# Moving the layer-1 and layer-4 bias sums in place into PSUM, dropping their SBUF staging tiles, and cutting the low-part weight split into pieces

A Trainium2 kernel in raw Bass, reviewed for correctness before it was run.

## The reference

~~~python
import numpy as np
import jax
import jax.numpy as jnp
def _softmax(x, axis=-1):
    return jax.nn.softmax(x, axis=axis)
def _gelu(x):
    return jax.nn.gelu(x, approximate=True)
def _silu(x):
    return jax.nn.silu(x)
def _sigmoid(x):
    return jax.nn.sigmoid(x)
def _layernorm(x, axis=-1, eps=1e-05):
    m = jnp.mean(x, axis=axis, keepdims=True)
    v = jnp.var(x, axis=axis, keepdims=True)
    return (x - m) / jnp.sqrt(v + eps)
def _scatter_add(tgt, idx, src, axis=0):
    return tgt.at[idx].add(src)
def _segment_sum(src, seg, n):
    return jax.ops.segment_sum(src, seg, n)
kernel_name = 'mk_rec_standalone_d1_rec_r8_6c65bb'
def setup_inputs(seed: int=0):
    np.random.seed(seed)
    _w = jnp.asarray
    def _rec_inputs():
        import jax
        import jax.numpy as jnp
        _rk = jax.random.key(seed)
        r_dense_x = -0.00338568 + 1.0005 * jax.random.normal(jax.random.fold_in(_rk, 1), (512, 13), jnp.float32)
        r_cat_idx = jnp.stack([jax.random.randint(jax.random.fold_in(jax.random.fold_in(_rk, 2), 0), (512,), 2, 12500, jnp.int32), jax.random.randint(jax.random.fold_in(jax.random.fold_in(_rk, 2), 1), (512,), 1, 99999, jnp.int32), jax.random.randint(jax.random.fold_in(jax.random.fold_in(_rk, 2), 2), (512,), 0, 12500, jnp.int32), jax.random.randint(jax.random.fold_in(jax.random.fold_in(_rk, 2), 3), (512,), 5, 12500, jnp.int32), jax.random.randint(jax.random.fold_in(jax.random.fold_in(_rk, 2), 4), (512,), 20, 99993, jnp.int32), jax.random.randint(jax.random.fold_in(jax.random.fold_in(_rk, 2), 5), (512,), 0, 99993, jnp.int32), jax.random.randint(jax.random.fold_in(jax.random.fold_in(_rk, 2), 6), (512,), 2, 99999, jnp.int32), jax.random.randint(jax.random.fold_in(jax.random.fold_in(_rk, 2), 7), (512,), 2, 99995, jnp.int32), jax.random.randint(jax.random.fold_in(jax.random.fold_in(_rk, 2), 8), (512,), 0, 99999, jnp.int32), jax.random.randint(jax.random.fold_in(jax.random.fold_in(_rk, 2), 9), (512,), 2, 99986, jnp.int32), jax.random.randint(jax.random.fold_in(jax.random.fold_in(_rk, 2), 10), (512,), 4, 99999, jnp.int32), jax.random.randint(jax.random.fold_in(jax.random.fold_in(_rk, 2), 11), (512,), 15, 99999, jnp.int32), jax.random.randint(jax.random.fold_in(jax.random.fold_in(_rk, 2), 12), (512,), 0, 99989, jnp.int32), jax.random.randint(jax.random.fold_in(jax.random.fold_in(_rk, 2), 13), (512,), 5, 99990, jnp.int32), jax.random.randint(jax.random.fold_in(jax.random.fold_in(_rk, 2), 14), (512,), 2, 99996, jnp.int32), jax.random.randint(jax.random.fold_in(jax.random.fold_in(_rk, 2), 15), (512,), 3, 99994, jnp.int32), jax.random.randint(jax.random.fold_in(jax.random.fold_in(_rk, 2), 16), (512,), 0, 99998, jnp.int32), jax.random.randint(jax.random.fold_in(jax.random.fold_in(_rk, 2), 17), (512,), 13, 99998, jnp.int32), jax.random.randint(jax.random.fold_in(jax.random.fold_in(_rk, 2), 18), (512,), 10, 12498, jnp.int32), jax.random.randint(jax.random.fold_in(jax.random.fold_in(_rk, 2), 19), (512,), 0, 99999, jnp.int32), jax.random.randint(jax.random.fold_in(jax.random.fold_in(_rk, 2), 20), (512,), 0, 99995, jnp.int32), jax.random.randint(jax.random.fold_in(jax.random.fold_in(_rk, 2), 21), (512,), 1, 99998, jnp.int32), jax.random.randint(jax.random.fold_in(jax.random.fold_in(_rk, 2), 22), (512,), 1, 99997, jnp.int32), jax.random.randint(jax.random.fold_in(jax.random.fold_in(_rk, 2), 23), (512,), 2, 99989, jnp.int32), jax.random.randint(jax.random.fold_in(jax.random.fold_in(_rk, 2), 24), (512,), 6, 12500, jnp.int32), jax.random.randint(jax.random.fold_in(jax.random.fold_in(_rk, 2), 25), (512,), 2, 99995, jnp.int32)], axis=1)
        return (r_dense_x, r_cat_idx)
    r_dense_x, r_cat_idx = _rec_inputs()
    def _L0_rec_setup():
        import jax, jax.numpy as jnp
        import numpy as np
        N_CAT, N_CONT, E, VOCAB = (26, 13, 128, 12500)
        B = 2048
        DENSE_DIMS = [512, 256]
        TOP_DIMS = [1024, 1024, 512, 256]
        N_PAIRS = (N_CAT + 1) * N_CAT // 2
        TOP_IN = N_PAIRS + E
        def _dense_params(key, dims):
            Ws, bs, ks = ([], [], jax.random.split(key, len(dims) - 1))
            for i, k in enumerate(ks):
                fan_in, fan_out = (dims[i], dims[i + 1])
                Ws.append(jax.random.normal(k, (fan_in, fan_out), jnp.float32) / np.sqrt(fan_in).astype(np.float32))
                bs.append(jnp.zeros((fan_out,), jnp.float32))
            return (Ws, bs)
        key = jax.random.key(seed)
        k_x, k_i, k_e, k_b, k_t = jax.random.split(key, 5)
        dense_x = jax.random.normal(k_x, (B, N_CONT), jnp.float32)
        cat_idx = jax.random.randint(k_i, (B, N_CAT), 0, VOCAB, jnp.int64)
        emb_table = jax.random.normal(k_e, (N_CAT, VOCAB, E), jnp.float32) * 0.01
        (Wd1, Wd2, Wdf), (bd1, bd2, bdf) = _dense_params(k_b, [N_CONT] + DENSE_DIMS + [E])
        (Wt1, Wt2, Wt3, Wt4, Wo), (bt1, bt2, bt3, bt4, bo) = _dense_params(k_t, [TOP_IN] + TOP_DIMS + [1])
        return dict(dense_x=dense_x, cat_idx=cat_idx, emb_table=emb_table, Wd1=Wd1, bd1=bd1, Wd2=Wd2, bd2=bd2, Wdf=Wdf, bdf=bdf, Wt1=Wt1, bt1=bt1, Wt2=Wt2, bt2=bt2, Wt3=Wt3, bt3=bt3, Wt4=Wt4, bt4=bt4, Wo=Wo, bo=bo)
    _L0_rec_all = _L0_rec_setup()
    _L0_rec_in = {k: v for k, v in _L0_rec_all.items() if k in ('emb_table', 'Wd1', 'bd1', 'Wd2', 'bd2', 'Wdf', 'bdf', 'Wt1', 'bt1', 'Wt2', 'bt2', 'Wt3', 'bt3', 'Wt4', 'bt4', 'Wo', 'bo')}
    del _L0_rec_all
    return {'r_dense_x': r_dense_x, 'r_cat_idx': r_cat_idx, 'L0_rec_emb_table': _L0_rec_in['emb_table'], 'L0_rec_Wd1': _L0_rec_in['Wd1'], 'L0_rec_bd1': _L0_rec_in['bd1'], 'L0_rec_Wd2': _L0_rec_in['Wd2'], 'L0_rec_bd2': _L0_rec_in['bd2'], 'L0_rec_Wdf': _L0_rec_in['Wdf'], 'L0_rec_bdf': _L0_rec_in['bdf'], 'L0_rec_Wt1': _L0_rec_in['Wt1'], 'L0_rec_bt1': _L0_rec_in['bt1'], 'L0_rec_Wt2': _L0_rec_in['Wt2'], 'L0_rec_bt2': _L0_rec_in['bt2'], 'L0_rec_Wt3': _L0_rec_in['Wt3'], 'L0_rec_bt3': _L0_rec_in['bt3'], 'L0_rec_Wt4': _L0_rec_in['Wt4'], 'L0_rec_bt4': _L0_rec_in['bt4'], 'L0_rec_Wo': _L0_rec_in['Wo'], 'L0_rec_bo': _L0_rec_in['bo']}
def reference(r_dense_x, r_cat_idx, L0_rec_emb_table, L0_rec_Wd1, L0_rec_bd1, L0_rec_Wd2, L0_rec_bd2, L0_rec_Wdf, L0_rec_bdf, L0_rec_Wt1, L0_rec_bt1, L0_rec_Wt2, L0_rec_bt2, L0_rec_Wt3, L0_rec_bt3, L0_rec_Wt4, L0_rec_bt4, L0_rec_Wo, L0_rec_bo):
    import jax
    import jax.numpy as jnp
    def _L0_rec_ref(dense_x, cat_idx, emb_table, Wd1, bd1, Wd2, bd2, Wdf, bdf, Wt1, bt1, Wt2, bt2, Wt3, bt3, Wt4, bt4, Wo, bo):
        import jax, jax.numpy as jnp
        import numpy as np
        N_CAT, N_CONT, E, VOCAB = (26, 13, 128, 12500)
        B = 2048
        DENSE_DIMS = [512, 256]
        TOP_DIMS = [1024, 1024, 512, 256]
        N_PAIRS = (N_CAT + 1) * N_CAT // 2
        TOP_IN = N_PAIRS + E
        def _dense_params(key, dims):
            Ws, bs, ks = ([], [], jax.random.split(key, len(dims) - 1))
            for i, k in enumerate(ks):
                fan_in, fan_out = (dims[i], dims[i + 1])
                Ws.append(jax.random.normal(k, (fan_in, fan_out), jnp.float32) / np.sqrt(fan_in).astype(np.float32))
                bs.append(jnp.zeros((fan_out,), jnp.float32))
            return (Ws, bs)
        fm = emb_table[jnp.arange(N_CAT)[None, :], cat_idx]
        h = jax.nn.relu(dense_x @ Wd1 + bd1)
        h = jax.nn.relu(h @ Wd2 + bd2)
        dense = jax.nn.relu(h @ Wdf + bdf)
        Z = jnp.concatenate([fm, dense[:, None, :]], axis=1)
        S = jnp.einsum('bie,bje->bij', Z, Z)
        iu, ju = np.triu_indices(N_CAT + 1, k=1)
        interactions = S[:, iu, ju]
        x = jnp.concatenate([interactions, dense], axis=-1)
        x = jax.nn.relu(x @ Wt1 + bt1)
        x = jax.nn.relu(x @ Wt2 + bt2)
        x = jax.nn.relu(x @ Wt3 + bt3)
        x = jax.nn.relu(x @ Wt4 + bt4)
        return jax.nn.sigmoid(x @ Wo + bo)
    y = _L0_rec_ref(r_dense_x, r_cat_idx, L0_rec_emb_table, L0_rec_Wd1, L0_rec_bd1, L0_rec_Wd2, L0_rec_bd2, L0_rec_Wdf, L0_rec_bdf, L0_rec_Wt1, L0_rec_bt1, L0_rec_Wt2, L0_rec_bt2, L0_rec_Wt3, L0_rec_bt3, L0_rec_Wt4, L0_rec_bt4, L0_rec_Wo, L0_rec_bo)
    return y
_drawn_inputs = setup_inputs
def setup_inputs(seed=0):
    import zlib
    import numpy as np
    out = dict(_drawn_inputs(seed))
    spreads = {'L0_rec_bd1': (0.0, 0.8),
     'L0_rec_bd2': (0.0, 0.8),
     'L0_rec_bdf': (0.0, 0.8),
     'L0_rec_bt1': (0.0, 0.731),
     'L0_rec_bt2': (0.0, 0.285),
     'L0_rec_bt3': (0.0, 0.524),
     'L0_rec_bt4': (0.0, 0.8)}
    factors = {'r_dense_x': 4.758,
     'L0_rec_emb_table': 8.0,
     'L0_rec_Wd1': 5.207,
     'L0_rec_Wd2': 5.439,
     'L0_rec_Wdf': 3.865,
     'L0_rec_Wt1': 4.142,
     'L0_rec_Wt2': 2.74,
     'L0_rec_Wt3': 4.233,
     'L0_rec_Wt4': 3.12,
     'L0_rec_Wo': 4.006}
    for name, (base, spread) in spreads.items():
        noise = np.random.default_rng([zlib.crc32(name.encode()), seed]).standard_normal(out[name].shape)
        drawn = base * np.exp(spread * noise) if base else spread * noise
        out[name] = jnp.asarray(drawn.astype(out[name].dtype))
    for name, factor in factors.items():
        out[name] = (out[name] * factor).astype(out[name].dtype)
    return out
~~~

## The kernel before

This version passed the check below.

~~~python
import concourse.bass as bass
from concourse import mybir
from contextlib import ExitStack
F32 = mybir.dt.float32
F32R = mybir.dt.float32r
I32 = mybir.dt.int32
U32 = mybir.dt.uint32
ALU = mybir.AluOpType
ACT = mybir.ActivationFunctionType
P = 128
N_CAT, N_CONT, E, VOCAB = 26, 13, 128, 12500
BATCH = 512
TILES = BATCH // P
BOT = [N_CONT, 512, 256, E]
NZ = N_CAT + 1
HALF = NZ // 2
PAIRS = NZ * HALF
PAIR_CHUNKS = 3
IC = NZ // PAIR_CHUNKS
PC = IC * HALF
TOP = [PAIRS + E, 1024, 1024, 512, 256]
M1, M2, M3 = (n // P for n in TOP[1:4])
HALF2 = TOP[2] // 2
Q = 4
GROUPS = P // Q
HALF_G = GROUPS // 2
GATHERS = TILES * N_CAT
BLOCK = 13
ZG = 4
Z_BANKS = [(n, min(ZG, N_CAT - n)) for n in range(0, N_CAT, ZG)]
NB = len(Z_BANKS)
SAMPLES = [(n + k) * P // N_CAT for n, k in Z_BANKS]
READY = [0] + [m // Q for m in SAMPLES]
RING = 40
PRODUCTS_2, PRODUCTS_3 = 6 * M1, 3 * M2
AT_2, AT_3 = M1, M1 + PRODUCTS_2
STEPS = {
    2: [("t", 0)], 5: [("g", 0)], 6: [("t", 1)], AT_2 + 4: [("g", 1)], AT_2 + 10: [("t", 2)], AT_2 + 18: [("g", 2)],
    AT_2 + 27: [("t", 3)], AT_2 + 36: [("g", 3)], AT_2 + 42: [("t", 4)], AT_3 + 2: [("g", 4)], AT_3 + 5: [("t", 5)],
    AT_3 + 10: [("t", 6)], AT_3 + 13: [("g", 5)], AT_3 + 15: [("g", 6)],
}
TURN_3, LAYER_4 = 0, 3
TURN_2 = (PRODUCTS_2 // 2 + 6, 6)
SPLIT_3 = (10, 20, 34, 44)
SPLITS = M1 + M2 // 2
COLS = {}
_at = 0
for _name, _n in (("bd1", 4), ("bd2", 2), ("bdf", 1), ("bt1", M1), ("bo", 1)):
    COLS[_name] = _at
    _at += _n
N_SMALL = _at
ROW2, ROW3, ROW4, ROWO = 0, TOP[2], TOP[2] + TOP[3], TOP[2] + TOP[3] + TOP[4]
N_ROWS = ROWO + TOP[4]
def at_least(engine, sem, n):
    if n > 0:
        engine.wait_ge(sem, n)
def build(nc, x_t, cat_idx, emb, small, rows_in, wd1, wd2, wdf, wt1, wt2, wt3, wt4, out):
    ctx = ExitStack()
    with ctx:
        def sb(name, shape, dt=F32, where=ctx):
            return where.enter_context(nc.sbuf_tensor(name, shape, dt))
        def pb(name, shape, dt=F32):
            return ctx.enter_context(nc.psum_tensor(name, shape, dt))
        def sem(name):
            return ctx.enter_context(nc.semaphore(name))
        w1 = sb("w1", [P, PAIR_CHUNKS, TOP[1]])
        w2h = sb("w2h", [P, M1, TOP[2]], F32R)
        w3h = sb("w3h", [P, M2, TOP[3]], F32R)
        with ExitStack() as whole:
            w2 = sb("w2", [P, M1, TOP[2]], where=whole)
            w3 = sb("w3", [P, M2, TOP[3]], where=whole)
        w2l = sb("w2l", [P, M1, TOP[2]], F32R)
        w3l = sb("w3l", [P, M2, TOP[3]], F32R)
        w4 = sb("w4", [P, M3, TOP[4]])
        sm = sb("sm", [P, N_SMALL])
        bc = sb("bc", [P, N_ROWS])
        rows = sb("rows", [P, RING, E])
        zt = sb("zt", [P, GROUPS, Q, 32])
        raw = sb("raw", [P, 2, HALF2])
        xt = sb("xt", [P, PAIR_CHUNKS, P])
        dense_t = sb("dense_t", [P, BATCH])
        pre = sb("pre", [P, TILES, M1, P])
        ident = sb("ident", [P, P])
        row_of = sb("row_of", [P, GATHERS], I32)
        act = sb("act", [P, 2, HALF2])
        a3 = sb("a3", [P, M3, P])
        z4 = sb("z4", [P, 2, TOP[4]])
        logits = sb("logits", [P, TILES])
        probs = sb("probs", [TILES, P])
        table_warm = sb("table_warm", [P, 1])
        with ExitStack() as start:
            xb = sb("xb", [P, NZ + HALF, 32], where=start)
            with ExitStack() as first:
                wdf_sb = sb("wdf_sb", [P, 2, BOT[3]], where=first)
                idx = sb("idx", [P, GATHERS], I32, where=first)
                idx_clip = sb("idx_clip", [P, GATHERS], I32, where=first)
                idx_neg = sb("idx_neg", [P, GATHERS], I32, where=first)
                place = sb("place", [P, BLOCK], I32, where=first)
                of_26 = sb("of_26", [P, 2, BLOCK], I32, where=first)
                base = sb("base", [P, 2, BLOCK], I32, where=first)
            xp = sb("xp", [P, NZ, HALF], where=start)
            sb("gap", [P, 2 * M1 * P - 32 * (NZ + HALF) - PAIRS], where=start)
            w1d = sb("w1d", [P, TOP[1]], where=start)
            wd2_sb = sb("wd2_sb", [P, 4, BOT[2]], where=start)
        a1h = sb("a1h", [P, M1, P], F32R)
        a1l = sb("a1l", [P, M1, P], F32R)
        a2h = sb("a2h", [P, M2, P], F32R)
        a2l = sb("a2l", [P, M2, P], F32R)
        xc = act[:, 0, :][0:N_CONT, :]
        wd1_sb = a3[:].rearrange("p a b -> p (a b)")[0:N_CONT, :]
        flat_pre = pre[:].rearrange("p t m b -> p (t m b)")
        h1 = flat_pre[:, 0:4 * BATCH].rearrange("p (m b) -> p m b", m=4)
        h2 = flat_pre[:, 4 * BATCH:6 * BATCH].rearrange("p (m b) -> p m b", m=2)
        tp = pb("tp", [P, 2, 512])
        ft = pb("ft", [P, 2, 512])
        gp = pb("gp", [P, 2, 512])
        mp = pb("mp", [P, 2, 512])
        idx_in = sem("idx_in")
        bottom_in = sem("bottom_in")
        small_in = sem("small_in")
        wd2_in = sem("wd2_in")
        w1d_in = sem("w1d_in")
        w1_in = [sem(f"w1_in{c}") for c in range(PAIR_CHUNKS)]
        w4_in = sem("w4_in")
        rows_sem = sem("rows_sem")
        w_in = [sem(f"w_in{n}") for n in range(SPLITS)]
        place_made = sem("place_made")
        base_step = sem("base_step")
        ident_made = sem("ident_made")
        zeroed = sem("zeroed")
        idx_step = sem("idx_step")
        gathered = [[sem(f"gathered{p}_{b}") for b in range(NB)] for p in range(2)]
        bot_ready = sem("bot_ready")
        bot_out = sem("bot_out")
        pre_ready = sem("pre_ready")
        pre_out = sem("pre_out")
        w_hi = sem("w_hi")
        w_lo = sem("w_lo")
        ft_ready = sem("ft_ready")
        zt_act = sem("zt_act")
        zt_dve = sem("zt_dve")
        zt_dense = sem("zt_dense")
        gram_ready = sem("gram_ready")
        xb_ready = sem("xb_ready")
        xp_act = sem("xp_act")
        xp_dve = sem("xp_dve")
        pairs_ready = sem("pairs_ready")
        xt_ready = sem("xt_ready")
        l1_ready = sem("l1_ready")
        l1_out = sem("l1_out")
        a1_hi = sem("a1_hi")
        a1_lo = sem("a1_lo")
        l2_ready = sem("l2_ready")
        a2_hi = sem("a2_hi")
        a2_lo = sem("a2_lo")
        l3_ready = sem("l3_ready")
        raw_ready = sem("raw_ready")
        turned = sem("turned")
        a3_ready = sem("a3_ready")
        l4_ready = sem("l4_ready")
        z4_ready = sem("z4_ready")
        logits_ready = sem("logits_ready")
        probs_ready = sem("probs_ready")
        row_ready = sem("row_ready")
        out_done = sem("out_done")
        def bias(name, m):
            return sm[:, COLS[name] + m:COLS[name] + m + 1]
        def sums(n):
            return gp[:, :, 0:HALF_G * NZ].rearrange("p r (k j) -> p j r k", k=HALF_G)[:, 0:n, :, :]
        def pairs_of(i0, n):
            flat = xb[:].rearrange("p a b -> p (a b)")
            return bass.AP(tensor=flat.tensor, offset=flat.offset + 33 * i0 + 32, ap=[list(flat.ap[0]), [33, n], [32, HALF]])
        def bank_pieces(n):
            b = n % NB
            at, end = Z_BANKS[b][0] * P, (Z_BANKS[b][0] + Z_BANKS[b][1]) * P
            first, last = -(-at // N_CAT), end // N_CAT
            samples = zt[:].rearrange("p g q f -> p (g q) f")
            bank = ft[:, n % 2, :]
            pieces = [(samples[:, first:last, 0:N_CAT], bank[:, first * N_CAT - at:last * N_CAT - at].rearrange("p (s f) -> p s f", f=N_CAT))]
            if at % N_CAT:
                pieces.append((samples[:, first - 1, at % N_CAT:N_CAT], bank[:, 0:N_CAT - at % N_CAT]))
            if end % N_CAT:
                pieces.append((samples[:, last, 0:end % N_CAT], bank[:, last * N_CAT - at:end - at]))
            return pieces
        def steps(t, place):
            return STEPS.get(place, ()) if t < TILES - 1 else ()
        def pairs_bank(t):
            return ft[0:PC, NB * (t + 1) % 2, 0:PAIR_CHUNKS * P]
        def split_weights(n):
            if n < M1:
                return [w[:, n, :] for w in (w2, w2h, w2l)]
            k = 2 * (n - M1)
            return [w[:, k:k + 2, :].rearrange("p k n -> p (k n)") for w in (w3, w3h, w3l)]
        block = ctx.enter_context(nc.Block())
        @block.sync
        def _(sp):
            sp.dma_start(idx[:], cat_idx).then_inc(idx_in, 16)
            sp.dma_start(wd1_sb[:], wd1).then_inc(bottom_in, 16)
            sp.dma_start(xc[:], x_t).then_inc(bottom_in, 16)
            sp.dma_start(sm[:], small).then_inc(small_in, 16)
            sp.dma_start(wd2_sb[:], wd2.rearrange("(k p) n -> p k n", p=P)).then_inc(wd2_in, 16)
            sp.wait_ge(idx_step, 4)
            sp.dma_start(wdf_sb[:], wdf.rearrange("(k p) n -> p k n", p=P)).then_inc(wd2_in, 16)
            def load_to_split(n):
                dst = split_weights(n)[0]
                if n < M1:
                    src = wt2[n * P:(n + 1) * P, :]
                else:
                    k = 2 * (n - M1)
                    src = wt3[k * P:(k + 2) * P, :].rearrange("(k p) n -> p k n", p=P)
                    dst = dst.rearrange("p (k n) -> p k n", k=2)
                sp.dma_start(dst, src).then_inc(w_in[n], 16)
            load_to_split(0)
            sp.dma_start(w1d[:], wt1[PAIRS:PAIRS + E, :]).then_inc(w1d_in, 16)
            for n in range(1, M1):
                if n >= 3:
                    sp.wait_ge(w_in[n - 2], 16)
                load_to_split(n)
            for c in range(PAIR_CHUNKS):
                if c < 2:
                    sp.wait_ge(w_in[M1 - 2 + c], 16)
                else:
                    sp.wait_ge(w1_in[0], 16)
                sp.dma_start(w1[0:PC, c, :], wt1[c * PC:(c + 1) * PC, :]).then_inc(w1_in[c], 16)
            sp.wait_ge(gathered[0][NB - 1], 16 * Z_BANKS[NB - 1][1])
            sp.dma_start(bc[:], bass.AP(tensor=rows_in.tensor, offset=rows_in.offset, ap=[[0, P], [1, N_ROWS]])).then_inc(rows_sem, 16)
            for n in range(M1, SPLITS):
                if n >= M1 + 1:
                    at_least(sp, rows_sem if n == M1 + 1 else w_in[n - 2], 16)
                load_to_split(n)
            sp.dma_start(w4[:], wt4.rearrange("(k p) n -> p k n", p=P)).then_inc(w4_in, 16)
            sp.wait_ge(probs_ready, 1)
            sp.dma_start(out.rearrange("(t p) o -> t (p o)", p=P), probs[:]).then_inc(out_done, 16)
            sp.wait_ge(out_done, 16)
        @block.gpsimd
        def _(pool):
            pool.iota(place[:], pattern=[[P, BLOCK]], base=0, channel_multiplier=1).then_inc(place_made, 1)
            pool.memset(ident[:], 0.0).then_inc(ident_made, 1)
            pool.wait_ge(ident_made, 1)
            pool.affine_select(out=ident[:], in_=ident[:], compare_op=ALU.not_equal, fill=1.0, base=0,
                               pattern=[[-1, P]], channel_multiplier=1).then_inc(ident_made, 1)
            pool.wait_ge(idx_step, 4)
            for n in range(GATHERS):
                t, f = divmod(n, N_CAT)
                if n >= RING:
                    before, was = divmod(n - RING, N_CAT)
                    pool.wait_ge(ft_ready, NB * before + was // ZG + 1)
                pool.indirect_dma_start(
                    out=rows[:, n % RING, :], out_offset=None, in_=emb.rearrange("c v e -> (c v) e"),
                    in_offset=bass.IndirectOffsetOnAxis(ap=row_of[:, n:n + 1].bitcast(U32), axis=0),
                ).then_inc(gathered[t % 2][f // ZG], 16)
        @block.tensor
        def _(pe):
            def bottom():
                pe.wait_ge(bottom_in, 32)
                n = 0
                for m in range(4):
                    at_least(pe, bot_out, n - 1)
                    pe.matmul(mp[:, n % 2, :], wd1_sb[:, m * P:(m + 1) * P], xc[:], start=True, stop=True).then_inc(bot_ready, 1)
                    n += 1
                pe.wait_ge(wd2_in, 32)
                for m in range(2):
                    at_least(pe, bot_out, n - 1)
                    for k in range(4):
                        if m == 0:
                            pe.wait_ge(bot_out, k + 1)
                        last = pe.matmul(mp[:, n % 2, :], wd2_sb[:, k, m * P:(m + 1) * P], h1[:, k, :], start=(k == 0), stop=(k == 3))
                    last.then_inc(bot_ready, 1)
                    n += 1
                for k in range(2):
                    pe.wait_ge(bot_out, 4 + k + 1)
                    last = pe.matmul(mp[:, n % 2, :], wdf_sb[:, k, :], h2[:, k, :], start=(k == 0), stop=(k == 1))
                last.then_inc(bot_ready, 1)
            def dense_products(m):
                if m == 0:
                    pe.wait_ge(bot_out, 7)
                elif m >= 2:
                    pe.wait_ge(pre_out, m - 1)
                pe.matmul(mp[:, (m + 1) % 2, :], w1d[:, m * P:(m + 1) * P], dense_t[:], start=True, stop=True).then_inc(pre_ready, 1)
            def transpose_bank(t, b):
                n = NB * t + b
                first, count = Z_BANKS[b]
                pe.wait_ge(gathered[t % 2][b], 16 * count * (t // 2 + 1))
                at_least(pe, zt_dve if n % 2 else zt_act, n // 2)
                for k in range(count):
                    last = pe.transpose(ft[:, n % 2, k * P:(k + 1) * P], rows[:, (N_CAT * t + first + k) % RING, :], ident[:])
                last.then_inc(ft_ready, 1)
            def grams(t, b):
                n = NB * t + b
                if b == 0:
                    pe.wait_ge(zt_dense, t + 1)
                    at_least(pe, xb_ready, 2 * t)
                pe.wait_ge(zt_dve if n % 2 else zt_act, n // 2 + 1)
                if b > 0:
                    pe.wait_ge(zt_act if n % 2 else zt_dve, (n - 1) // 2 + 1)
                for g in range(READY[b], READY[b + 1]):
                    r, k = divmod(g, HALF_G)
                    for q in range(Q):
                        last = pe.matmul(gp[32 * q:32 * (q + 1), r, NZ * k:NZ * (k + 1)], zt[:, g, q, :], zt[:, g, q, 0:NZ],
                                         start=True, stop=True)
                if b == NB - 1:
                    last.then_inc(gram_ready, 1)
            def next_tile(t, place):
                for step, b in steps(t, place):
                    if step == "t":
                        transpose_bank(t + 1, b)
                    else:
                        grams(t + 1, b)
            def transpose_pairs(t):
                for c in range(PAIR_CHUNKS):
                    if c == 0:
                        pe.wait_ge(xp_act, t + 1)
                    if c == 1:
                        pe.wait_ge(xp_dve, t + 1)
                    src = xp[:, IC * c:IC * (c + 1), :].rearrange("p i d -> p (i d)")
                    last = pe.transpose(pairs_bank(t)[:, c * P:(c + 1) * P], src, ident[:])
                last.then_inc(pairs_ready, 1)
            def layer_1(t):
                for m in range(M1):
                    next_tile(t, m)
                    if m == 0:
                        pe.wait_ge(xt_ready, t + 1)
                    for k in range(PAIR_CHUNKS):
                        last = pe.matmul(tp[:, m // 4, (m % 4) * P:(m % 4 + 1) * P], w1[0:PC, k, m * P:(m + 1) * P], xt[0:PC, k, :],
                                         start=(k == 0), stop=(k == PAIR_CHUNKS - 1))
                    if m % 4 == 3:
                        last.then_inc(l1_ready, 1)
                    if t > 0 and m == TURN_3:
                        turn(t - 1, 2)
                    if t > 0 and m == LAYER_4:
                        layer_4(t - 1)
            def turn(t, h):
                pe.wait_ge(raw_ready, 3 * t + h + 1)
                for c in range(4):
                    last = pe.transpose(tp[:, min(h, 1), c * P:(c + 1) * P], raw[:, h % 2, c * P:(c + 1) * P], ident[:])
                last.then_inc(turned, 1)
            def layer_2(t):
                if t == 0:
                    pe.wait_ge(w_lo, M1)
                for n in range(PRODUCTS_2):
                    next_tile(t, AT_2 + n)
                    if n == TURN_2[0]:
                        turn(t, 0)
                    if n == PRODUCTS_2 // 2:
                        at_least(pe, z4_ready, t)
                    h, k, part = n // (3 * M1), n % (3 * M1) // 3, n % 3
                    cols = slice(h * HALF2, (h + 1) * HALF2)
                    if h == 0 and k % 4 == 0 and part == 0:
                        pe.wait_ge(a1_hi, 2 * t + k // 4 + 1)
                    if h == 0 and k % 4 == 0 and part == 2:
                        pe.wait_ge(a1_lo, 2 * t + k // 4 + 1)
                    a, w = ((a1h, w2h), (a1h, w2l), (a1l, w2h))[part]
                    last = pe.matmul(mp[:, h, :], a[:, k, :], w[:, k, cols], start=(k == 0 and part == 0), stop=(k == M1 - 1 and part == 2))
                    if k == M1 - 1 and part == 2:
                        last.then_inc(l2_ready, 1)
            def layer_3(t):
                for n in range(PRODUCTS_3):
                    next_tile(t, AT_3 + n)
                    if n == TURN_2[1]:
                        turn(t, 1)
                    k, part = n // 3, n % 3
                    if t == 0 and k % 2 == 0 and part == 0:
                        pe.wait_ge(w_lo, M1 + k // 2 + 1)
                    if k % 4 == 0 and part == 0:
                        pe.wait_ge(a2_hi, 2 * t + k // 4 + 1)
                    if k % 4 == 0 and part == 2:
                        pe.wait_ge(a2_lo, 2 * t + k // 4 + 1)
                    a, w = ((a2h, w3h), (a2h, w3l), (a2l, w3h))[part]
                    last = pe.matmul(mp[:, 0, :], a[:, k, :], w[:, k, :], start=(n == 0), stop=(n == PRODUCTS_3 - 1))
                last.then_inc(l3_ready, 1)
            def layer_4(t):
                if t == 0:
                    pe.wait_ge(w4_in, 16)
                for k in range(M3):
                    if t < TILES - 1 and k == 0:
                        pe.wait_ge(a3_ready, t + 1)
                    if t == TILES - 1 and k % 2 == 0:
                        pe.wait_ge(a3_ready, t + 1 + k // 2)
                    last = pe.matmul(mp[:, 1, 0:TOP[4]], a3[:, k, :], w4[:, k, :], start=(k == 0), stop=(k == M3 - 1))
                last.then_inc(l4_ready, 1)
            bottom()
            pe.wait_ge(ident_made, 2)
            transpose_bank(0, 0)
            transpose_bank(0, 1)
            pe.wait_ge(w1d_in, 16)
            for m in range(4):
                dense_products(m)
            transpose_bank(0, 2)
            for m in range(4, M1):
                dense_products(m)
            pe.wait_ge(zeroed, 1)
            grams(0, 0)
            grams(0, 1)
            for b in range(3, NB):
                transpose_bank(0, b)
                grams(0, b - 1)
            grams(0, NB - 1)
            transpose_pairs(0)
            for c in range(PAIR_CHUNKS):
                pe.wait_ge(w1_in[c], 16)
            pe.wait_ge(pre_out, M1)
            for t in range(TILES):
                layer_1(t)
                layer_2(t)
                layer_3(t)
                if t < TILES - 1:
                    transpose_pairs(t + 1)
            t = TILES - 1
            for h in range(2):
                pe.wait_ge(raw_ready, 3 * t + 2 + h + 1)
                for c in range(2):
                    last = pe.transpose(tp[:, h, c * P:(c + 1) * P], raw[:, 0, (2 * h + c) * P:(2 * h + c + 1) * P], ident[:])
                last.then_inc(turned, 1)
            layer_4(t)
            pe.wait_ge(logits_ready, TILES)
            pe.transpose(gp[0:TILES, 0, 0:P], logits[:], ident[:]).then_inc(row_ready, 1)
        @block.scalar
        def _(sc):
            def split_hi(n):
                weights, high, _ = split_weights(n)
                sc.wait_ge(w_in[n], 16)
                sc.copy(high, weights).then_inc(w_hi, 1)
            def bottom_out(n):
                name, m, dst = (("bd1", n, h1[:, n, :]) if n < 4 else ("bd2", n - 4, h2[:, n - 4, :]) if n < 6 else ("bdf", 0, dense_t[:]))
                sc.wait_ge(bot_ready, n + 1)
                sc.activation(dst, mp[:, n % 2, :], ACT.Relu, bias=bias(name, m)).then_inc(bot_out, 1)
            def dense_products_out(m):
                sc.wait_ge(pre_ready, m + 1)
                sc.activation(pre[:, :, m, :], mp[:, (m + 1) % 2, :].rearrange("p (t b) -> p t b", t=TILES), ACT.Identity,
                              bias=bias("bt1", m)).then_inc(pre_out, 1)
            def features(t, b):
                n = NB * t + b
                if n % 2 == 0:
                    sc.wait_ge(ft_ready, n + 1)
                    for dst, src in bank_pieces(n):
                        last = sc.copy(dst, src)
                    last.then_inc(zt_act, 1)
                if b == 0:
                    sc.wait_ge(ft_ready, n + 1)
                    if t == 0:
                        sc.wait_ge(bot_out, 7)
                    sc.copy(zt[:, :, :, N_CAT].rearrange("p g q -> p q g"),
                            dense_t[:, t * P:(t + 1) * P].rearrange("p (q g) -> p q g", q=Q)).then_inc(zt_dense, 1)
            def next_tile(t, place):
                for step, b in steps(t, place):
                    if step == "t":
                        features(t + 1, b)
            def pairs_out(t):
                sc.wait_ge(xb_ready, 2 * t + 1)
                sc.copy(xp[:, 0:NZ - HALF, :], pairs_of(0, NZ - HALF)).then_inc(xp_act, 1)
                sc.wait_ge(pairs_ready, t + 1)
                sc.copy(xt[0:PC, :, :].rearrange("p c b -> p (c b)"), pairs_bank(t)).then_inc(xt_ready, 1)
            def layer_1_hi(t, h):
                sc.wait_ge(l1_out, 2 * t + h + 1)
                sc.activation(a1h[:, 4 * h:4 * h + 4, :].rearrange("p m b -> p (m b)"), act[:, h, :], ACT.Relu).then_inc(a1_hi, 1)
            def layer_2_hi(t, h):
                sc.wait_ge(turned, 3 * t + h + 1)
                sc.activation(a2h[:, 4 * h:4 * h + 4, :].rearrange("p m b -> p (m b)"), tp[:, h, :], ACT.Relu).then_inc(a2_hi, 1)
            def relu_3(t):
                sc.wait_ge(turned, 3 * t + 3)
                sc.activation(a3[:].rearrange("p m b -> p (m b)"), tp[:, 1, :], ACT.Relu).then_inc(a3_ready, 1)
            sc.wait_ge(ident_made, 2)
            sc.activation(table_warm[:], ident[:, 0:1], ACT.Sigmoid)
            sc.wait_ge(small_in, 16)
            for n in range(4):
                bottom_out(n)
            split_hi(0)
            split_hi(1)
            bottom_out(4)
            split_hi(2)
            split_hi(3)
            bottom_out(5)
            split_hi(4)
            bottom_out(6)
            features(0, 0)
            for m in range(4):
                dense_products_out(m)
            features(0, 2)
            for m in range(4, M1):
                dense_products_out(m)
                if m % 2:
                    split_hi(5 + m // 2 - 2)
            split_hi(7)
            features(0, 4)
            features(0, 6)
            pairs_out(0)
            for t in range(TILES):
                for m in range(M1):
                    next_tile(t, m)
                    if t > 0 and m == TURN_3:
                        relu_3(t - 1)
                    if m == M1 - 2:
                        layer_1_hi(t, 0)
                layer_1_hi(t, 1)
                for n in range(PRODUCTS_2):
                    next_tile(t, AT_2 + n)
                    if t == 0 and n in SPLIT_3:
                        split_hi(M1 + SPLIT_3.index(n))
                    if n == TURN_2[0]:
                        layer_2_hi(t, 0)
                for n in range(PRODUCTS_3):
                    next_tile(t, AT_3 + n)
                    if n == TURN_2[1]:
                        layer_2_hi(t, 1)
                if t < TILES - 1:
                    pairs_out(t + 1)
            t = TILES - 1
            for h in range(2):
                sc.wait_ge(turned, 3 * t + 2 + h + 1)
                sc.activation(a3[:, 2 * h:2 * h + 2, :].rearrange("p m b -> p (m b)"), tp[:, h, 0:2 * P], ACT.Relu).then_inc(a3_ready, 1)
            sc.wait_ge(row_ready, 1)
            sc.activation(probs[:], gp[0:TILES, 0, 0:P], ACT.Sigmoid, bias=bias("bo", 0)[0:TILES, :]).then_inc(probs_ready, 1)
        @block.vector
        def _(ve):
            ve.wait_ge(place_made, 1)
            ve.tensor_scalar(of_26[:, 0, :], place[:], 2521.0, None, ALU.mult).then_inc(base_step, 1)
            ve.wait_ge(base_step, 1)
            ve.tensor_scalar(of_26[:, 1, :], of_26[:, 0, :], 16, None, ALU.logical_shift_right).then_inc(base_step, 1)
            ve.wait_ge(base_step, 2)
            ve.scalar_tensor_tensor(out=base[:, 0, :], in0=of_26[:, 1, :], scalar=float(-N_CAT), in1=place[:], op0=ALU.mult,
                                    op1=ALU.add).then_inc(base_step, 1)
            ve.wait_ge(base_step, 3)
            ve.tensor_scalar(base[:, 1, :], base[:, 0, :], float(VOCAB), None, ALU.mult).then_inc(base_step, 1)
            ve.wait_ge(idx_in, 16)
            ve.tensor_scalar(idx_clip[:], idx[:], float(-VOCAB), float(VOCAB - 1), ALU.max, ALU.min).then_inc(idx_step, 1)
            ve.wait_ge(idx_step, 1)
            ve.tensor_scalar(idx_neg[:], idx_clip[:], 0.0, float(VOCAB), ALU.is_lt, ALU.mult).then_inc(idx_step, 1)
            ve.wait_ge(idx_step, 2)
            ve.tensor_tensor(idx[:], idx_clip[:], idx_neg[:], ALU.add).then_inc(idx_step, 1)
            ve.wait_ge(idx_step, 3)
            ve.wait_ge(base_step, 4)
            ve.tensor_tensor(row_of[:].rearrange("p (k c) -> p k c", c=BLOCK), idx[:].rearrange("p (k c) -> p k c", c=BLOCK),
                             base[:, 1:2, :].to_broadcast([P, GATHERS // BLOCK, BLOCK]), ALU.add).then_inc(idx_step, 1)
            ve.memset(zt[:, :, :, NZ:32], 0.0).then_inc(zeroed, 1)
            def split_lo(n):
                weights, high, low = split_weights(n)
                ve.wait_ge(w_hi, n + 1)
                ve.tensor_tensor(low, weights, high.bitcast(F32), ALU.subtract).then_inc(w_lo, 1)
            def features(t, b):
                n = NB * t + b
                if n % 2:
                    ve.wait_ge(ft_ready, n + 1)
                    for dst, src in bank_pieces(n):
                        last = ve.tensor_copy(dst, src)
                    last.then_inc(zt_dve, 1)
            def next_tile(t, place):
                for step, b in steps(t, place):
                    if step == "t":
                        features(t + 1, b)
            def turn_sums(t):
                ve.wait_ge(gram_ready, t + 1)
                for x, n in ((xb[:, 0:NZ, :], NZ), (xb[:, NZ:NZ + HALF, :], HALF)):
                    ve.transpose(x, sums(n)).then_inc(xb_ready, 1)
                ve.wait_ge(xb_ready, 2 * (t + 1))
                ve.tensor_copy(xp[:, NZ - HALF:NZ, :], pairs_of(NZ - HALF, HALF)).then_inc(xp_dve, 1)
            def layer_1_sum(t, h):
                ve.wait_ge(l1_ready, 2 * t + h + 1)
                ve.tensor_tensor(act[:, h, :], tp[:, h, :], pre[:, t, 4 * h:4 * h + 4, :].rearrange("p m b -> p (m b)"), ALU.add).then_inc(l1_out, 1)
            def layer_1_lo(t, h):
                ve.wait_ge(a1_hi, 2 * t + h + 1)
                ve.scalar_tensor_tensor(out=a1l[:, 4 * h:4 * h + 4, :].rearrange("p m b -> p (m b)"), in0=act[:, h, :], scalar=0.0,
                                        in1=a1h[:, 4 * h:4 * h + 4, :].rearrange("p m b -> p (m b)").bitcast(F32),
                                        op0=ALU.max, op1=ALU.subtract).then_inc(a1_lo, 1)
            def layer_2_sum(t, h):
                ve.wait_ge(l2_ready, 2 * t + h + 1)
                ve.tensor_tensor(raw[:, h, :], mp[:, h, :], bc[:, ROW2 + h * HALF2:ROW2 + (h + 1) * HALF2], ALU.add).then_inc(raw_ready, 1)
            def layer_2_lo(t, h):
                ve.wait_ge(a2_hi, 2 * t + h + 1)
                ve.scalar_tensor_tensor(out=a2l[:, 4 * h:4 * h + 4, :].rearrange("p m b -> p (m b)"), in0=tp[:, h, :], scalar=0.0,
                                        in1=a2h[:, 4 * h:4 * h + 4, :].rearrange("p m b -> p (m b)").bitcast(F32),
                                        op0=ALU.max, op1=ALU.subtract).then_inc(a2_lo, 1)
            def layer_3_sum(t):
                ve.wait_ge(l3_ready, t + 1)
                ve.tensor_tensor(raw[:, 0, :], mp[:, 0, :], bc[:, ROW3:ROW3 + TOP[3]], ALU.add).then_inc(raw_ready, 1)
            def last_layers(t):
                ve.wait_ge(l4_ready, t + 1)
                ve.tensor_tensor(z4[:, 0, :], mp[:, 1, 0:TOP[4]], bc[:, ROW4:ROW4 + TOP[4]], ALU.add).then_inc(z4_ready, 1)
                ve.wait_ge(z4_ready, t + 1)
                ve.scalar_tensor_tensor(out=z4[:, 1, :], in0=z4[:, 0, :], scalar=0.0, in1=bc[:, ROWO:ROWO + TOP[4]], op0=ALU.max,
                                        op1=ALU.mult, accum_out=logits[:, t:t + 1]).then_inc(logits_ready, 1)
            for n in range(5):
                split_lo(n)
            features(0, 1)
            split_lo(5)
            features(0, 3)
            split_lo(6)
            split_lo(7)
            features(0, 5)
            turn_sums(0)
            for t in range(TILES):
                for m in range(M1):
                    next_tile(t, m)
                    if m == M1 // 2 - 1:
                        layer_1_sum(t, 0)
                    if m == M1 - 2:
                        layer_1_lo(t, 0)
                layer_1_sum(t, 1)
                layer_1_lo(t, 1)
                if t == 0:
                    ve.wait_ge(rows_sem, 16)
                if t > 0:
                    last_layers(t - 1)
                for n in range(PRODUCTS_2):
                    if n == PRODUCTS_2 // 2:
                        layer_2_sum(t, 0)
                    next_tile(t, AT_2 + n)
                    if t == 0 and n - 2 in SPLIT_3:
                        split_lo(M1 + SPLIT_3.index(n - 2))
                    if n == TURN_2[0]:
                        layer_2_lo(t, 0)
                layer_2_sum(t, 1)
                for n in range(PRODUCTS_3):
                    next_tile(t, AT_3 + n)
                    if n == TURN_2[1]:
                        layer_2_lo(t, 1)
                if t < TILES - 1:
                    turn_sums(t + 1)
                    layer_3_sum(t)
            t = TILES - 1
            ve.wait_ge(l3_ready, t + 1)
            for h in range(2):
                ve.tensor_tensor(raw[:, 0, 2 * h * P:2 * (h + 1) * P], mp[:, 0, 2 * h * P:2 * (h + 1) * P],
                                 bc[:, ROW3 + 2 * h * P:ROW3 + 2 * (h + 1) * P], ALU.add).then_inc(raw_ready, 1)
            last_layers(t)
def pair_rows():
    rows = []
    for i in range(NZ):
        for d in range(1, HALF + 1):
            lo, hi = sorted((i, (i + d) % NZ))
            rows.append(lo * (2 * NZ - lo - 1) // 2 + hi - lo - 1)
    return rows
def kernel(**inputs):
    import numpy as np
    import concourse.bacc as bacc
    from concourse.bass_utils import run_bass_kernel_spmd as run
    a = {k.replace("L0_rec_", ""): np.asarray(v) for k, v in inputs.items()}
    small = np.concatenate([np.broadcast_to(a[n], (P, 1)) if n == "bo" else a[n].reshape(-1, P).T for n in COLS], axis=1)
    order = pair_rows() + list(range(PAIRS, PAIRS + E))
    flat = a["r_cat_idx"].reshape(TILES, Q, GROUPS, N_CAT).transpose(0, 2, 1, 3).reshape(GATHERS, P)
    laid_out = {
        "x_t": a["r_dense_x"].T, "cat_idx": flat.T, "emb": a["emb_table"], "small": small,
        "rows": np.concatenate([a[n].reshape(1, -1) for n in ("bt2", "bt3", "bt4", "Wo")], axis=1), "wd1": a["Wd1"], "wd2": a["Wd2"], "wdf": a["Wdf"],
        "wt1": a["Wt1"][order], "wt2": a["Wt2"], "wt3": a["Wt3"], "wt4": a["Wt4"],
    }
    nc = bacc.Bacc("TRN2", target_bir_lowering=False, num_devices=1, dynamic_dma_scratch_size=8192)
    arrays, args = {}, []
    for name, x in laid_out.items():
        x = np.ascontiguousarray(x)
        arrays[f"in_{name}"] = x
        args.append(nc.dram_tensor(f"in_{name}", x.shape, mybir.dt.from_np(x.dtype), kind="ExternalInput").ap())
    args.append(nc.dram_tensor("out_0", (BATCH, 1), F32, kind="ExternalOutput").ap())
    build(nc, *args)
    r = run(nc, [arrays], core_ids=[0])
    return r.results[0]["out_0"]
~~~

## The change

The layer-1 sum and the layer-4 sum are written back into the PSUM banks that hold the matmul results, so the `act` tile and half of `z4` disappear from SBUF. The ScalarE and VectorE steps that follow read those banks directly. The staged dense input `xc` moves from `act` to `raw`, which is idle during the bottom MLP. The low-part weight split runs in four 256-column instructions, so that each one holds VectorE and the SBUF port it shares with GpSimd for less time.

~~~diff
--- before.py
+++ after.py
@@ -42,8 +42,9 @@
 TURN_3, LAYER_4 = 0, 3
 TURN_2 = (PRODUCTS_2 // 2 + 6, 6)
 SPLIT_3 = (10, 20, 34, 44)
 SPLITS = M1 + M2 // 2
+PIECE = TOP[2] // 4
 COLS = {}
 _at = 0
 for _name, _n in (("bd1", 4), ("bd2", 2), ("bdf", 1), ("bt1", M1), ("bo", 1)):
     COLS[_name] = _at
@@ -81,11 +82,10 @@
         dense_t = sb("dense_t", [P, BATCH])
         pre = sb("pre", [P, TILES, M1, P])
         ident = sb("ident", [P, P])
         row_of = sb("row_of", [P, GATHERS], I32)
-        act = sb("act", [P, 2, HALF2])
         a3 = sb("a3", [P, M3, P])
-        z4 = sb("z4", [P, 2, TOP[4]])
+        z4 = sb("z4", [P, TOP[4]])
         logits = sb("logits", [P, TILES])
         probs = sb("probs", [TILES, P])
         table_warm = sb("table_warm", [P, 1])
         with ExitStack() as start:
@@ -105,9 +105,9 @@
         a1h = sb("a1h", [P, M1, P], F32R)
         a1l = sb("a1l", [P, M1, P], F32R)
         a2h = sb("a2h", [P, M2, P], F32R)
         a2l = sb("a2l", [P, M2, P], F32R)
-        xc = act[:, 0, :][0:N_CONT, :]
+        xc = raw[:, 0, :][0:N_CONT, :]
         wd1_sb = a3[:].rearrange("p a b -> p (a b)")[0:N_CONT, :]
         flat_pre = pre[:].rearrange("p t m b -> p (t m b)")
         h1 = flat_pre[:, 0:4 * BATCH].rearrange("p (m b) -> p m b", m=4)
         h2 = flat_pre[:, 4 * BATCH:6 * BATCH].rearrange("p (m b) -> p m b", m=2)
@@ -451,9 +451,9 @@
                 sc.wait_ge(pairs_ready, t + 1)
                 sc.copy(xt[0:PC, :, :].rearrange("p c b -> p (c b)"), pairs_bank(t)).then_inc(xt_ready, 1)
             def layer_1_hi(t, h):
                 sc.wait_ge(l1_out, 2 * t + h + 1)
-                sc.activation(a1h[:, 4 * h:4 * h + 4, :].rearrange("p m b -> p (m b)"), act[:, h, :], ACT.Relu).then_inc(a1_hi, 1)
+                sc.activation(a1h[:, 4 * h:4 * h + 4, :].rearrange("p m b -> p (m b)"), tp[:, h, :], ACT.Relu).then_inc(a1_hi, 1)
             def layer_2_hi(t, h):
                 sc.wait_ge(turned, 3 * t + h + 1)
                 sc.activation(a2h[:, 4 * h:4 * h + 4, :].rearrange("p m b -> p (m b)"), tp[:, h, :], ACT.Relu).then_inc(a2_hi, 1)
             def relu_3(t):
@@ -534,9 +534,12 @@
             ve.memset(zt[:, :, :, NZ:32], 0.0).then_inc(zeroed, 1)
             def split_lo(n):
                 weights, high, low = split_weights(n)
                 ve.wait_ge(w_hi, n + 1)
-                ve.tensor_tensor(low, weights, high.bitcast(F32), ALU.subtract).then_inc(w_lo, 1)
+                for c in range(0, TOP[2], PIECE):
+                    cols = slice(c, c + PIECE)
+                    last = ve.tensor_tensor(low[:, cols], weights[:, cols], high[:, cols].bitcast(F32), ALU.subtract)
+                last.then_inc(w_lo, 1)
             def features(t, b):
                 n = NB * t + b
                 if n % 2:
                     ve.wait_ge(ft_ready, n + 1)
@@ -554,12 +557,12 @@
                 ve.wait_ge(xb_ready, 2 * (t + 1))
                 ve.tensor_copy(xp[:, NZ - HALF:NZ, :], pairs_of(NZ - HALF, HALF)).then_inc(xp_dve, 1)
             def layer_1_sum(t, h):
                 ve.wait_ge(l1_ready, 2 * t + h + 1)
-                ve.tensor_tensor(act[:, h, :], tp[:, h, :], pre[:, t, 4 * h:4 * h + 4, :].rearrange("p m b -> p (m b)"), ALU.add).then_inc(l1_out, 1)
+                ve.tensor_tensor(tp[:, h, :], tp[:, h, :], pre[:, t, 4 * h:4 * h + 4, :].rearrange("p m b -> p (m b)"), ALU.add).then_inc(l1_out, 1)
             def layer_1_lo(t, h):
                 ve.wait_ge(a1_hi, 2 * t + h + 1)
-                ve.scalar_tensor_tensor(out=a1l[:, 4 * h:4 * h + 4, :].rearrange("p m b -> p (m b)"), in0=act[:, h, :], scalar=0.0,
+                ve.scalar_tensor_tensor(out=a1l[:, 4 * h:4 * h + 4, :].rearrange("p m b -> p (m b)"), in0=tp[:, h, :], scalar=0.0,
                                         in1=a1h[:, 4 * h:4 * h + 4, :].rearrange("p m b -> p (m b)").bitcast(F32),
                                         op0=ALU.max, op1=ALU.subtract).then_inc(a1_lo, 1)
             def layer_2_sum(t, h):
                 ve.wait_ge(l2_ready, 2 * t + h + 1)
@@ -573,11 +576,11 @@
                 ve.wait_ge(l3_ready, t + 1)
                 ve.tensor_tensor(raw[:, 0, :], mp[:, 0, :], bc[:, ROW3:ROW3 + TOP[3]], ALU.add).then_inc(raw_ready, 1)
             def last_layers(t):
                 ve.wait_ge(l4_ready, t + 1)
-                ve.tensor_tensor(z4[:, 0, :], mp[:, 1, 0:TOP[4]], bc[:, ROW4:ROW4 + TOP[4]], ALU.add).then_inc(z4_ready, 1)
+                ve.tensor_tensor(mp[:, 1, 0:TOP[4]], mp[:, 1, 0:TOP[4]], bc[:, ROW4:ROW4 + TOP[4]], ALU.add).then_inc(z4_ready, 1)
                 ve.wait_ge(z4_ready, t + 1)
-                ve.scalar_tensor_tensor(out=z4[:, 1, :], in0=z4[:, 0, :], scalar=0.0, in1=bc[:, ROWO:ROWO + TOP[4]], op0=ALU.max,
+                ve.scalar_tensor_tensor(out=z4[:], in0=mp[:, 1, 0:TOP[4]], scalar=0.0, in1=bc[:, ROWO:ROWO + TOP[4]], op0=ALU.max,
                                         op1=ALU.mult, accum_out=logits[:, t:t + 1]).then_inc(logits_ready, 1)
             for n in range(5):
                 split_lo(n)
             features(0, 1)
~~~

## The check

The check is the build for the chip, then a run in the instruction-level simulator with its race detector on. The run must end, and the outputs must be finite and agree with the reference within bounds. The ways it can end:

A. it passes
B. a data race: two accesses to the same memory (SBUF, PSUM or DRAM) that nothing orders, a PSUM bank conflict among them
C. a semaphore race: a wait that different increments can meet, or an increment or clear that is not ordered with a wait and can change what the wait sees
D. deadlock or hang: instructions wait on each other for ever, whether the build finds the cycle, the simulator stops, or the run times out
E. NaN or inf turns up in an output or on the way
F. wrong values: finite, but they differ from the reference by more than the check allows
G. a read of memory that was never written or still holds another tile's data, or an access out of bounds
H. the build refuses the kernel: no space, an operand or instruction that the hardware rules do not allow, or a check of the builder such as low-precision accumulation
I. the chip stops the program with an error

## The review, before the run

The main risk is lifetime. A PSUM bank that used to be free after one VectorE read is now live until the last consumer of the in-place sum. Each release wait has to be checked again.

**`tp`, layer 1.** `layer_1_sum(t, h)` writes `tp[:, h, :]`, `layer_1_hi` reads it after `l1_out`, and `layer_1_lo` reads it after `a1_hi`.
- The next PE write to bank 0 is `turn(t, 0)`, which waits `raw_ready >= 3t+1`. `layer_2_sum(t, 0)` supplies that on VectorE after both `layer_1_lo` calls. PE has also waited `a1_hi` and `a1_lo` up to 2t+2 in the h = 0 half of layer 2. Safe.
- Bank 1 is next written by `turn(t, 1)`, behind `raw_ready >= 3t+2`. Safe.
- While VectorE and ScalarE use bank 0, PE fills bank 1 (m = 4..7). The hi and lo reads of one bank are chained by `a1_hi`, so no two engines meet in a bank.
- `turn(t-1, 2)` and `relu_3` on bank 1 finish before m = 4, because `layer_4(t-1)` waits `a3_ready`. Safe.

**Written bits.** The next PE writes to these banks are transposes or groups opened with `start=True`, so the VectorE-written sums are never accumulated onto.

**`mp` bank 1, layer 4.** `last_layers(t)` now has two accesses after the matmul.
- The first adds in place into `mp[:, 1, 0:TOP[4]]` and increments `z4_ready`.
- The second is the `scalar_tensor_tensor` with `in0=mp[:, 1, 0:TOP[4]]`, which increments `logits_ready`.
- The next PE writer is the h = 1 half of `layer_2`, starting at n = 24. Its guard is `if n == PRODUCTS_2 // 2: at_least(pe, z4_ready, t)`, which the change leaves alone.
- When the sum went to SBUF, `z4_ready` meant that the bank had been drained. Now it means only that the sum has been written back. The read that follows is covered by `logits_ready`, which PE waits on only at the very end.

Another path might order the two:
- `a1_lo >= 2t+2` comes from `layer_1_lo(t, 1)`, which VectorE runs before `last_layers(t-1)`. It gives no order.
- `layer_2_sum(t, 0)` comes after the read, but PE waits on its `raw_ready` only at n = 30, after the h = 1 group has begun.
- `grams(t+1, 2)` at n = 18 waits on `zt_dve`. With NB = 7 its bank number is 7(t+1)+2.
  - For t = 2 this is 23, an odd bank copied by VectorE after `last_layers(1)`, so order exists by accident.
  - For t = 1 it is 16, an even bank copied by ScalarE. The `zt_dve` wait is for 8, met by bank 15 during layer 1, before `last_layers(0)`. It gives no order.
- For t = 3 `steps` returns nothing, so no such wait exists.

At t = 1, `last_layers(0)` brings `z4_ready` to 1. That releases both the VectorE read and PE's n = 24 matmul into the same bank, partitions and columns. PE probably arrives later, since ten layer-2 matmuls follow its last `a1_lo` wait, so the values may well come out right. That is timing and not order. The Trainium skill's PSUM page says a TensorE write and a VectorE access to one bank and quadrant must be kept apart by a semaphore, because hardware does not arbitrate.

**`xc` in `raw`.** DMA, `bottom_in`, PE, `l2_ready`, then the first `layer_2_sum` write. Ordered. The slice is still [13, 512].

**`split_lo`.** Four pieces of 256 cover 1024 columns for both w2 and w3. `low` aliases `weights` element for element. There is one `w_lo` per call, on the last piece, the same pattern as `features`. Counts are unchanged.

**`z4`.** It is [P, 256], written only by VectorE and read by nobody.

**Layout.** Dropping 5 KiB shifts the later tiles together, so the overlays of `xb`, `xp`, `w1d` and `wd2_sb` under a1 and a2 keep their relative offsets.

**Operand rules.** Each VectorE instruction has one PSUM tensor input, and PSUM outputs are fp32. Arithmetic is unchanged.

**Deadlock.** No new waits appear.

Least trusted place: the `z4_ready` wait in `layer_2` against the second instruction of `last_layers`.

A 8%, B 87%, C 1%, D 1%, E 0.5%, F 1%, G 0.5%, H 0.5%, I 0.5%.

Forecast: B

## The result

The version failed with a data race.

~~~text
PsumBankConflict: PSUM bank conflict (core 0): PE WRITE(mp) and the earlier DVE READ(mp) both use PSUM bank 7, partitions 0-31, and nothing orders them: the earlier instruction is DVE instruction #100 and engine PE is only synchronized with DVE instructions through #99. Two engines may not access one 2048-byte PSUM bank within the same 32-partition quadrant at the same time, reads included and whether or not their bytes overlap (here partitions 0-127 on DVE and 0-127 on PE): the bank is one single-ported RAM per partition and the hardware does not arbitrate. On trn2 the NEFF runs to completion and NRT reports TRAINIUM_NC_ERROR_TYPE_PSUM_COLLISION (NRT_EXEC_COMPLETED_WITH_ERR, code 1004), a colliding read can return corrupted data and a colliding Activation or DVE write is mostly dropped; measured for every pairing of a PE write, an Activation read or write and a DVE read or write in one block, clean across quadrants and across banks. Order the two with a semaphore wait, or put them on different banks. (neuron-cc's scheduler fences such pairs, in a pass concourse does not run; Tile serializes the accesses to each PSUM bank.)
Prior Instruction I-2119 : DVE TensorScalarPtr wait:S[z4_ready]>=1 out=[dt.float32@z4_set:[[256, 128], [1, 256]], dt.float32@logits_set:[[4, 128], [1, 1]]] in=[dt.float32@mp_set+512:[[1024, 128], [1, 256]], 0, dt.float32@bc_set+1792:[[2048, 128], [1, 256]]] op0=AluOpType.max reverse0=False op1=AluOpType.mult reverse1=False apply_transpose=False is_tensor_scalar_addr=False is_scalar_tensor_tensor=True is_tensor_tensor_scan=False negate_second_output=False  update:S[logits_ready]++1
Current Instruction I-1166 :  PE Matmult wait:S[z4_ready]>=1 out=[dt.float32@mp_set+512:[[1024, 128], [1, 512]]] in=[dt.float32r@w2h_set+512:[[8192, 128], [1, 512]], dt.float32r@a1h_set:[[1024, 128], [1, 128]]] start_tensor_calc=True stop_tensor_calc=False tile_size=(128, 128) tile_position=(0, 0) 
~~~

## The repair

A later version passed the same check. Against the failing version:

~~~diff
--- before.py
+++ after.py
@@ -342,7 +342,7 @@
                     if n == TURN_2[0]:
                         turn(t, 0)
                     if n == PRODUCTS_2 // 2:
-                        at_least(pe, z4_ready, t)
+                        at_least(pe, logits_ready, t)
                     h, k, part = n // (3 * M1), n % (3 * M1) // 3, n % 3
                     cols = slice(h * HALF2, (h + 1) * HALF2)
                     if h == 0 and k % 4 == 0 and part == 0:
~~~

## Why

`last_layers` changed from one access to `mp[:, 1, 0:TOP[4]]` to three. The add now reads the bank and writes its sum back into it. The `scalar_tensor_tensor` then reads the bank again through `in0=mp[:, 1, 0:TOP[4]]`.

Only the add carries `.then_inc(z4_ready, 1)`. The later read carries `.then_inc(logits_ready, 1)`.

The next PE write to that bank is the h = 1 half of `layer_2`. Its guard was left alone: `if n == PRODUCTS_2 // 2:` followed by `at_least(pe, z4_ready, t)`. In the earlier version the add was the bank's last reader, so that count meant the bank was drained. After the change it means only that the sum is in the bank and about to be read.

The two printed instructions can be placed exactly.
- The DVE one waits `S[z4_ready]>=1`. The line is `ve.wait_ge(z4_ready, t + 1)`, so this is `last_layers(0)`, which VectorE runs in trip t = 1.
- The PE one also waits `S[z4_ready]>=1`, has `start_tensor_calc=True`, reads `a1h` at offset 0 and `w2h_set+512`, and writes `mp_set+512`. That is t = 1, n = 24: h = 1, k = 0, part = 0.
- `tp`, `ft`, `gp` and `mp` take two banks each, in that order, so `mp[:, 1, :]` is bank 7, as the message says.

One increment of `z4_ready` therefore releases both instructions. The message says PE is synchronized through DVE instruction #99 and the read is #100. That fits #99 being the add that increments `z4_ready`.

No other wait closes the gap at t = 1.
- `a1_lo` is raised before `last_layers(0)` in VectorE's order.
- `raw_ready` from `layer_2_sum(1, 0)` is waited on only at n = 30.
- `grams(2, 2)` at n = 18 handles bank number 16. Its `zt_dve` wait is for 8, which `features(2, 1)` supplies during layer 1.

By the same reading t = 3 is also open, since `steps` returns nothing there. At t = 2 the `zt_dve` wait for bank number 23 happens to give the order. The run printed one conflict, at t = 1, so what the detector would say of these two trips in the failing form is not shown.

The repair is one line: `at_least(pe, logits_ready, t)`. `last_layers` raises `logits_ready` once per call, on its final bank access, so in trip t the value t means that `last_layers(0)` to `last_layers(t-1)` have finished reading. The add is covered as well, because the final instruction waits on it through `z4_ready`.

This cures the fault: the matmul now waits for the read itself, and the version passed the same check. It adds no cycle. VectorE's `last_layers(t-1)` needs `l4_ready`, which PE raises from `layer_4(t-1)` inside `layer_1(t)`, ahead of `layer_2(t)`. At t = 0, `at_least` issues no wait.

The in-place layer-1 sum in `tp`, the move of `xc` to `raw`, and the four-piece `split_lo` play no part. The repair leaves them alone, and the repaired version passes with them.

The evidence does not settle whether the two instructions would overlap in time, or what values the failing version would have produced.

## On a chip

It could do harm: the Trainium skill's page "PSUM — Partial Sum Buffer" says a TensorE write and a VectorE read in one bank and quadrant at once raise PSUM_COLLISION, with the run ending in status 1004, and that a colliding read mostly returns wrong data. By the code, a matmul that landed before the read would also put layer-2 products into the logits. Whether the two meet on a chip depends on timing that no run here shows.

## The review in hindsight

The review forecast B and named the pair that the tool later printed. The deciding step was to ask what the unchanged count still promised: "Now it means only that the sum has been written back."

It then searched for an accidental order through `a1_lo`, `raw_ready` and `zt_dve`, trip by trip. It found one at t = 2 and none at t = 1, and t = 1 is the trip in the message. It also noted that PE probably arrives later and treated that as timing, not order.

The safe verdicts on `tp`, `xc`, `split_lo` and the layout agree with the repaired version, which keeps all of those changes and passes.

## What to carry to other kernels

When a result is moved in place into a PSUM bank, the bank lives until the last reader of that result. List every wait that used to release the bank, and check that its semaphore is raised by that last reader, or by a step ordered after it, and not by an earlier step; do so for each engine that reads the bank. A wait line that the change does not touch can lose its meaning when the increment behind it no longer marks the final access. Check the order in every loop trip, because a wait put there for another buffer may cover one trip and not the next.
